# A change to a kernel

A Trainium2 kernel in raw Bass. Each change is traced through the code before it is run; then its result is given, and at the end why.

## The inputs

From the reference program:

~~~python
kernel_name = 'mk_hybrid_d2_jaxref_r8_b9fbe5'
~~~

The reference program's inputs, by name, type and shape:

~~~text
L0_attn_a_x: float32 [16, 256, 128]
L0_attn_a_ln_w: float32 [128]
L0_attn_a_ln_b: float32 [128]
L0_attn_a_w_qkv: float32 [128, 192]
L0_attn_a_w_out: float32 [64, 128]
L0_attn_b_Wg: float32 [128, 128]
L0_attn_b_Wc: float32 [128, 128]
L0_attn_b_w1: float32 [128, 128]
L0_attn_b_w2: float32 [128, 128]
L0_attn_b_w3: float32 [128, 128]
L0_attn_b_ln_w: float32 [128]
L0_attn_b_ffn_w: float32 [128]
L0_ffn_router_w: float32 [160, 128]
L0_ffn_expert_bias: float32 [160]
L0_ffn_w_gate: float32 [160, 64, 128]
L0_ffn_w_down: float32 [160, 128, 64]
L0_ffn_w_gate_shared: float32 [64, 128]
L0_ffn_w_down_shared: float32 [128, 64]
L1_attn_a_W_in: float32 [128, 512]
L1_attn_a_b_in: float32 [512]
L1_attn_a_conv_w: float32 [256, 1, 4]
L1_attn_a_conv_b: float32 [256]
L1_attn_a_A: float32 [256, 16]
L1_attn_a_C: float32 [256, 16]
L1_attn_a_Dp: float32 [256]
L1_attn_a_W_out: float32 [256, 128]
L1_attn_a_b_out: float32 [128]
L1_attn_b_wq: float32 [128, 128]
L1_attn_b_wk: float32 [128, 128]
L1_attn_b_wv: float32 [128, 128]
L1_attn_b_wo: float32 [128, 128]
L1_ffn_W_r: float32 [128, 128]
L1_ffn_W_k: float32 [128, 128]
L1_ffn_W_v: float32 [128, 128]
L1_ffn_mu_r: float32 [128]
L1_ffn_mu_k: float32 [128]
~~~

## The kernel

This version passes the check below. Parts that the changes do not touch are left out, as marked.

~~~python
from contextlib import ExitStack
import concourse.bass as bass
from concourse import mybir
F32 = mybir.dt.float32
BF16 = mybir.dt.bfloat16
I32 = mybir.dt.int32
ACT = mybir.ActivationFunctionType
ALU = mybir.AluOpType
AX = mybir.AxisListType
P = 128
D = 128
SEQ = 256
NSEQ = 16
TOK = NSEQ * SEQ
TILES = TOK // P
TPI = 4
STEPS = TILES // TPI
W = TPI * P
EPS = 1e-5
RMS_EPS = 1e-6
DH = 8
SPLIT = 6 * DH
HROWS = 64
NEG = -1.0e30
START = 2
class Signal:
    def __init__(self, nc, ctx, name, per=1, steps=STEPS, start=START):
        self.sem = ctx.enter_context(nc.semaphore(name))
        self.per, self.steps, self.start = per, steps, start
    def at(self, run, i, c=None):
        return i * self.per + (self.start + run * self.steps * self.per + (self.per if c is None else c))
    def before(self, run, i):
        return self.at(run, i, 0)
    def end(self, run):
        return self.start + (run + 1) * self.steps * self.per
LAYERS = ("cos", "moe", "glru", "moe", "mamba", "ffn", "rope", "ffn")
def program(nc, a):
    ctx = ExitStack()
    with ctx:
# ... lines 40 to 42 left out
        def signal(name, per=1, steps=STEPS, start=START):
            s = Signal(nc, ctx, name, per, steps, start)
            signals.append(s)
            return s
        def semaphore(name):
            return ctx.enter_context(nc.semaphore(name))
        psum = ctx.enter_context(nc.psum_tensor("psum", [P, 8, 512], F32))
        X = sb("X", [P, TILES, D])
# ... lines 51 to 63 left out
        GATHER_AT = ARENA - TPI * 8 * D
        GLRU_AT = GATHER_AT - 7 * W
        arena = sb("arena", [P, ARENA])
        used = [0]
        def view(shape, dt=F32, at=None):
            n = 1
            for k in shape[1:]:
                n *= k
            words = n if dt in (F32, I32) else (n + 1) // 2
            o = used[0] if at is None else at
            used[0] = o + words
            assert used[0] <= ARENA, used[0]
            v = arena[0:shape[0], o:o + words]
            if dt != F32:
                v = v.bitcast(dt)
            if len(shape) > 2:
                names = [f"d{k}" for k in range(len(shape) - 1)]
                v = v.rearrange("p (" + " ".join(names) + ") -> p " + " ".join(names),
                                **{m: k for m, k in zip(names[1:], shape[2:])})
            return v
# ... lines 84 to 96 left out
        def weight(name, shape, dt=F32, src=None):
            t = sb("w_" + name, shape, dt)
            weights.append((t, a[name] if src is None else src))
            return t
# ... lines 101 to 110 left out
            def one(self):
                self.c += 1
                return 1
# ... lines 114 to 119 left out
        def inverse_deviations(pool, i, r, second=None):
            pool.wait_ge(f_mv.sem, f_mv.at(r, i))
            stand(pool)
            scale, offset = (1.0, EPS) if second is None else (1.0 + second, EPS * second)
# ... lines 124 to 133 left out
        used[0] = 0
# ... lines 135 to 169 left out
        def cos_vector(dve, layer):
# ... lines 171 to 204 left out
            def add(i):
                dve.wait_ge(a_y.sem, a_y.at(0, i))
                xs = X[:, bass.ds(i * TPI, TPI), :].rearrange("p t d -> p (t d)")
                dve.tensor_tensor(xs, psum[:, 0, :], xs, ALU.add).then_inc(a_x.sem, 1)
            def step(i, u, first=False, left=STEPS):
                if left >= 1:
                    normal(i + 1)
                if not first:
                    add(i - 1)
                if left >= 3:
                    front(i + 3)
                if left >= 1:
                    keys(i + 1, 1 - u)
                if left >= 2:
                    squares(i + 2)
                divide(i)
# ... lines 221 to 247 left out
        def cos_scalar(act, layer):
# ... lines 249 to 262 left out
            def rows(s):
# ... lines 264 to 275 left out
            def step(i, u, left=STEPS):
                weigh(i, 0)
                weigh(i, 1)
                if left >= 2:
                    tokens(i + 2)
                weigh(i, 2)
                if left >= 2:
                    projected(i + 2)
                if left >= 1:
                    rows(i + 1)
                weigh(i, 3)
                if left >= 1:
                    queries(i + 1, 1 - u)
                if left >= 2:
                    roots(i + 2)
# ... lines 291 to 345 left out
        def weigh_values(pe, n, vp, pr, between=None):
            for half in range(2):
                for kt in range(2):
                    if between is not None and half + kt:
                        between()
                    for r in range(4):
                        lo, hi = (0, 256) if kt == 0 else (128, 256)
                        mm = pe.matmul(psum[32 * r:32 * r + 32, 3, 256 * half + lo:256 * half + hi],
# ... lines 354 to 356 left out
                                       skip_group_check=True, tile_position=(0, 32 * r))
            return mm
        def cos_tensor(pe, layer):
# ... lines 360 to 368 left out
            def transposes(s):
                pe.wait_ge(a_qrows.sem, a_qrows.at(0, s))
                pe.wait_ge(a_krows.sem, a_krows.at(0, s))
                for b in range(2):
                    for k, rows in ((0, Qs), (1, Ks)):
                        if b:
                            done = (a_qt, a_kt)[k]
                            pe.wait_ge(done.sem, done.at(0, s, 1))
                        for c in range(4):
                            for t in range(2):
                                h = (2 * b + t) * 8 + 2 * c
                                mm = pe.transpose(psum_b16(1 + k)[:, c, P * t:P * t + P],
                                                  rows[:, h:h + 2, :].rearrange("p h k -> p (h k)"), identb[:])
                        mm.then_inc(a_tr.sem, 1)
            def scores(i, u, n):
# ... lines 384 to 387 left out
                for r in range(4):
                    b, h = head_of(n, r) // 8, head_of(n, r) % 8
                    c, lo = h // 2, HROWS * (h % 2)
# ... lines 391 to 407 left out
            def step(i, u, first=False, left=STEPS):
                scores(i, u, 0)
                scores(i, u, 1)
                if not first:
                    output(i - 1)
                values(i, u, 0)
                scores(i, u, 2)
                if left >= 2:
                    pe.wait_ge(a_x.sem, a_x.before(0, i))
                    front_tensor(pe, i + 2, layer)
                values(i, u, 1)
                if left >= 2:
                    project(i + 2)
                scores(i, u, 3)
                values(i, u, 2)
                if left >= 1:
                    if left >= 2:
                        pe.wait_ge(a_qkv.sem, a_qkv.at(0, i + 2))
                    transposes(i + 1)
                values(i, u, 3)
# ... lines 428 to 484 left out
        used[0] = GLRU_AT
# ... lines 486 to 518 left out
        def glru_vector(dve, i, run, ahead, between):
# ... lines 520 to 542 left out
            xs = X[:, TPI * i:TPI * i + TPI, :].rearrange("p t d -> p (t d)")
# ... lines 544 to 584 left out
        used[0] = 0
# ... lines 586 to 602 left out
        def ffn_vector(dve, layer):
# ... lines 604 to 606 left out
            def step(i, left=STEPS):
# ... lines 608 to 625 left out
                xs = X[:, bass.ds(i * TPI, TPI), :].rearrange("p t d -> p (t d)")
# ... lines 627 to 647 left out
            def step(i, last):
                act.wait_ge(h_rk.sem, h_rk.at(run, i))
                act.wait_ge(h_mul.sem, h_mul.before(run, i))
                act.wait_ge(h_link.sem, h_link.before(run, i))
                act.activation(R_, psum[:, 1, :], ACT.Sigmoid).then_inc(h_r.sem, 1)
                if not last:
                    tokens(i + 1)
                    previous(i + 1)
# ... lines 656 to 667 left out
            def step(i, last):
                pe.wait_ge(h_mix.sem, h_mix.at(run, i))
                pe.wait_ge(h_r.sem, h_r.before(run, i))
                pe.wait_ge(h_k.sem, h_k.before(run, i))
                for j in range(TPI):
                    s = slice(P * j % SEQ, P * j % SEQ + P)
                    pe.matmul(psum[:, 1, P * j:P * j + P], MIX[:, 0, j // 2, s], wr_t[:], start=True, stop=True)
                pe.matmul(psum[:, 2, :], wk_t[:], MIX[:, 1].rearrange("p b q -> p (b q)"), start=True, stop=True).then_inc(h_rk.sem, 1)
                if not last:
                    front_tensor(pe, i + 1, r)
                pe.wait_ge(h_k.sem, h_k.at(run, i))
                pe.wait_ge(h_mul.sem, h_mul.before(run, i))
                for j in range(TPI):
                    mm = pe.matmul(psum[:, 3, P * j:P * j + P], KK[:, P * j:P * j + P], wv_t[:], start=True, stop=True)
                mm.then_inc(h_v.sem, 1)
# ... lines 683 to 686 left out
        used[0] = 0
        E2 = 2
        STATE = 16
        TAPS = 4
        w_in = weight("w_in", [D, 2 * E2, P])
        b_in = weight("b_in", [P, 2 * E2])
# ... lines 693 to 699 stand in the diff
        XP = view([P, E2, 2, TAPS - 1 + SEQ])
# ... lines 701 to 721 stand in the diff
        m_x = signal("m_x", 2)
        def mamba_vector(dve, layer):
            r = front_run(layer)
            for p in range(UNROLL):
                dve.wait_ge(c_st[p].sem, c_st[p].end(3))
# ... lines 727 to 733 left out
            def step(i, before, after):
                for t in before:
                    sum_rows(dve, t, run)
                convolve(i)
                for t in after:
                    sum_rows(dve, t, run)
# ... lines 740 to 746 stand in the diff
                    if k:
                        dve.wait_ge(m_conv.sem, m_conv.at(0, i, 2 * k))
                    for e in range(E2):
                        if k == 0:
                            ins = dve.tensor_scalar(XCS[:, e], XP[:, e, :, 0:SEQ], conv_w[:, e, 0:1], conv_b[:, e:e + 1], ALU.mult, ALU.add)
# ... lines 752 to 761 stand in the diff
                dve.wait_ge(m_out.sem, m_out.before(0, i))
                ym = lambda e: YM[:, e, :]
                for e in range(E2):
# ... lines 765 to 781 stand in the diff
                act.wait_ge(m_in.sem, m_in.before(0, i))
                act.activation(XT[:], psum[:, 0, :], ACT.Copy).then_inc(f_xt.sem, 1)
                act.wait_ge(m_in.sem, m_in.at(0, i))
                act.wait_ge(m_conv.sem, m_conv.before(0, i))
                for e in range(E2):
# ... lines 787 to 831 stand in the diff
                for e in range(2 * E2):
# ... lines 833 to 846 stand in the diff
                for j in range(TPI):
                    s = slice(P * j, P * j + P)
# ... lines 849 to 857 stand in the diff
        w_qkvt = weight("w_qkvt", [D, 3 * D])
        w_ot = weight("w_ot", [D, D])
        cos = weight("cos", [P, TPI, DH // 2])
        sin = weight("sin", [P, 2, TPI, DH // 2])
# ... lines 862 to 900 left out
        def rope_vector(dve, layer):
# ... lines 902 to 954 left out
            def add(i):
                dve.wait_ge(r_y.sem, r_y.at(0, i))
                xs = X[:, bass.ds(i * TPI, TPI), :].rearrange("p t d -> p (t d)")
                dve.tensor_tensor(xs, psum[:, 0, :], xs, ALU.add).then_inc(r_x.sem, 1)
            def step(i, u, first=False, left=STEPS):
                if left >= 1:
                    largest(i + 1, range(0, 8))
                if not first:
                    add(i - 1)
                if left >= 1:
                    largest(i + 1, range(8, 2 * NH))
                divide(i, 0)
                if left >= 1:
                    largest_rows(i + 1)
                if left >= 2:
                    turn(i + 2)
                divide(i, 1)
                if left >= 2:
                    keys(i + 2, u)
                if left >= 3:
                    front(i + 3)
# ... lines 976 to 993 left out
        def rope_scalar(act, layer):
# ... lines 995 to 1005 left out
            def rows(s):
# ... lines 1007 to 1098 left out
        def rope_tensor(pe, layer):
# ... lines 1100 to 1111 left out
            def transposes(s, k):
# ... lines 1113 to 1125 left out
                b, hh, rows = (k // 4, k // 2 % 2, (QS2, KS2)[k % 2]) if k < 8 else ((k - 8) // 2, k % 2, QS2)
# ... lines 1127 to 1175 left out
                def one():
                    largest(i + 1, 1 - u, [next(heads)])
# ... lines 1178 to 1230 left out
        NE = 160
        TOPK = 8
        INTER = 64
        ROUTED_SCALE = 2.5
        HALVES = 2
        HTILES = TILES // HALVES
        HSTEPS = STEPS // HALVES
        GROUP = 4
        UNROLL = 4
        SLOT_TILES = -(-(TOK * TOPK // HALVES // P + NE) // (GROUP * UNROLL)) * GROUP * UNROLL
        GROUPS = SLOT_TILES // GROUP
        OWN_GROUPS = NE // GROUP
        MORE_GROUPS = GROUPS - OWN_GROUPS
        assert NE % GROUP == 0 and (MORE_GROUPS * GROUP - 1) * P >= TOK * TOPK // HALVES - NE // GROUP * P
# ... lines 1245 to 1251 stand in the diff
        sh_down = weight("sh_down", [INTER, D])
        earlier_tokens = weight("earlier_tokens", [P, P], BF16)
        other_tokens = weight("other_tokens", [P, P], BF16)
        slot_tile = weight("slot_tile", [P, GROUP])
        onesb = sb("onesb", [P, P], BF16)
# ... lines 1257 to 1263 stand in the diff
        C9 = sb("C9", [P, TPI, TOPK + 1])
        SLOTS = sb("SLOTS", [P, TILES, TOPK], I32)
        WEIGHTS = sb("WEIGHTS", [P, TILES, TOPK])
# ... lines 1267 to 1271 left out
        used[0] = 0
        MASK = view([P, TILES, NE], BF16)
        PROB = view([P, TPI, NE])
        REST = view([P, TPI, NE])
# ... lines 1276 to 1282 stand in the diff
        OWN_END = view([P, NE])
        OWN = view([P, NE])
        DELTA = view([P, NE])
        OVER = view([P, TPI, NE])
# ... lines 1287 to 1289 left out
        EXT = view([P, W])
        STATS = view([P, HTILES, 6])
        MV = view([P, HTILES, 2])
# ... lines 1293 to 1301 stand in the diff
        GATHERED = view([P, TPI, TOPK, D])
        cleared = semaphore("cleared")
        blocked = semaphore("blocked")
# ... lines 1305 to 1324 left out
        o_own = semaphore("o_own")
# ... lines 1326 to 1330 left out
        s_slotm = signal("s_slotm", 1, TILES)
        s_slot = signal("s_slot", 14)
        s_idx = signal("s_idx")
        d_rows = [[signal(f"d_rows{h}{j}", 16 * TOPK, HSTEPS, start=0) for j in range(TPI)] for h in range(HALVES)]
# ... lines 1335 to 1342 stand in the diff
        c_h = signal("c_h", UNROLL, GSTEPS)
        c_he = signal("c_he", UNROLL, GSTEPS)
        c_y = signal("c_y", UNROLL, GSTEPS)
        c_ysb = signal("c_ysb", UNROLL, GSTEPS)
        def route_stats(dve, run, h):
            for t in range(HTILES):
                dve.bn_stats(STATS[:, t, :], X[:, HTILES * h + t, :]).then_inc(e_stat.sem, 1)
# ... lines 1350 to 1367 left out
        def route_vector(dve, run, i, last, between):
# ... lines 1369 to 1413 left out
            xs = X[:, TPI * i:TPI * i + TPI, :].rearrange("p t d -> p (t d)")
# ... lines 1415 to 1427 left out
        def slots(dve, run, h):
# ... lines 1429 to 1432 left out
            dve.tensor_scalar(COUNT, COUNT, -1, None, ALU.add).then_inc(link.sem, link.one())
# ... lines 1434 to 1440 left out
            dve.tensor_tensor_scan(INCL, ones_row[:], NTILES, 0.0, ALU.mult, ALU.add).then_inc(link.sem, link.one())
# ... lines 1442 to 1448 left out
            dve.tensor_scalar(DELTA, DELTA, float(P), float(NE * P), ALU.mult, ALU.add).then_inc(link.sem, link.one())
            dve.tensor_scalar(EXPERT_COL[:], EXPERT_COL[:], NE - 1.0, None, ALU.min).then_inc(o_col.sem, 1)
            dve.wait_ge(link.sem, link.so_far())
            dve.tensor_tensor(DELTA, DELTA, OWN_END, ALU.subtract).then_inc(link.sem, link.one())
            dve.wait_ge(o_row.sem, o_row.at(run, h))
# ... lines 1454 to 1475 stand in the diff
                                   0.0, ALU.mult, ALU.add).then_inc(link.sem, link.one())
            dve.wait_ge(link.sem, link.so_far())
            dve.tensor_tensor(PLACED, PLACED, MASK[:, TPI * i:TPI * i + TPI, :], ALU.mult).then_inc(link.sem, link.one())
# ... lines 1479 to 1484 left out
            dve.scalar_tensor_tensor(SLOT[:].rearrange("p t k -> p (t k)"), S8[:, 0:TPI * TOPK], -1.0, S8[:, 1:TPI * TOPK + 1],
                                     ALU.add, ALU.subtract).then_inc(link.sem, link.one())
            dve.wait_ge(link.sem, link.so_far())
            dve.tensor_scalar(IN_TILE[:], SLOT[:], P - 1, 2, ALU.bitwise_and, ALU.logical_shift_left).then_inc(link.sem, link.one())
            dve.tensor_scalar(TILE_OF[:], SLOT[:], 7, GROUP - 1, ALU.logical_shift_right, ALU.bitwise_and).then_inc(link.sem, link.one())
            dve.wait_ge(link.sem, link.so_far())
            dve.tensor_tensor(IN_TILE[:], IN_TILE[:], TILE_OF[:], ALU.bitwise_or).then_inc(link.sem, link.one())
            dve.tensor_scalar(SLOT[:], SLOT[:], ~(GROUP * P - 1), None, ALU.bitwise_and).then_inc(link.sem, link.one())
# ... lines 1493 to 1509 stand in the diff
            dve.wait_ge(g_rows[j].sem, g_rows[j].at(run, i))
            for k in range(TOPK):
                if k:
                    dve.wait_ge(g_sum.sem, g_sum.at(run, t, k))
                dve.scalar_tensor_tensor(X[:, t, :], GATHERED[:, j, k], WEIGHTS[:, t, k:k + 1], X[:, t, :], ALU.mult, ALU.add).then_inc(g_sum.sem, 1)
# ... lines 1515 to 1519 left out
        def dispatch(pool, run, h):
            for t in range(HTILES * h, HTILES * h + HTILES):
                pool.wait_ge(e_xn.sem, e_xn.at(run, t // TPI))
                pool.wait_ge(s_idx.sem, s_idx.at(run, t // TPI))
# ... lines 1524 to 1527 left out
        def gather(pool, run, h):
            for p in range(UNROLL):
                pool.wait_ge(c_st[p].sem, c_st[p].end(HALVES * run + h))
# ... lines 1531 to 1536 left out
        def route_scalar(act, run, h):
# ... lines 1538 to 1544 left out
            for i in range(HSTEPS * h, HSTEPS * h + HSTEPS):
# ... lines 1546 to 1549 left out
                act.activation(PROB, PROB, ACT.Sigmoid).then_inc(e_prob.sem, 1)
# ... lines 1551 to 1554 left out
                act.activation(HT, psum[0:INTER, 3, :], ACT.Copy).then_inc(e_ht.sem, 1)
        def rows_of_group(dram, g):
            return dram[bass.ds(g * (GROUP * P), GROUP * P), :].rearrange("(s q) d -> s q d", q=GROUP)
        def experts_scalar(act, run, h):
            hr = HALVES * run + h
            def load(g):
                if hr or g >= UNROLL:
                    act.wait_ge(c_tr.sem, c_tr.at(hr, 0, g - UNROLL + 1))
                act.dma_start(XSB[:, g % UNROLL], rows_of_group(slot_rows[h], GROUP_ORDER[g])).then_inc(c_ld[g % UNROLL].sem, 16)
            def transposed(g):
                act.wait_ge(c_tr.sem, c_tr.at(hr, 0, g + 1))
                act.wait_ge(c_h.sem, c_h.at(hr, 0, g - 1))
                act.activation(XSBT[:, g % UNROLL], psum[:, g % 2, :], ACT.Copy).then_inc(c_xt.sem, 1)
                if g + UNROLL < GROUPS:
                    load(g + UNROLL)
# ... lines 1570 to 1576 stand in the diff
            for j in range(TPI):
                act.wait_ge(d_rows[h][j].sem, d_rows[h][j].end(run))
# ... lines 1579 to 1589 left out
                    store(g - 1)
            store(GROUPS - 1)
# ... lines 1592 to 1607 stand in the diff
                if hr or g >= UNROLL:
                    sp.wait_ge(c_y.sem, c_y.at(hr, 0, g - UNROLL + 1))
                if n < OWN_GROUPS:
# ... lines 1611 to 1647 left out
        def count(pe, run, h):
            pe.wait_ge(e_mask.sem, e_mask.at(run, HSTEPS * h + HSTEPS - 1))
# ... lines 1650 to 1658 left out
        def rank(pe, run, t):
            if t % HTILES:
                pe.wait_ge(s_slotm.sem, s_slotm.at(run, t - 1))
                pe.matmul(psum[:, 7, 0:NE], other_tokens[:], MASK[:, t - 1, :], start=False, stop=True, skip_group_check=True)
# ... lines 1663 to 1705 stand in the diff
            pass
        def middle_vector(dve):
# ... lines 1708 to 1710 left out
            for h in range(HALVES):
                route_half(dve, 0, h, nothing)
# ... lines 1713 to 1730 stand in the diff
                if run:
                    break
                def sums(i):
                    def one(k):
                        if k < len(SUMS[i]):
                            sum_rows(dve, HTILES + SUMS[i][k], 0)
                    return one
                def places(i):
                    def two(k):
                        q = i - GLRU_AHEAD + 1
# ... lines 1741 to 1746 stand in the diff
                    return two
                glru_front(dve, 0, 0)
                for i in range(GLRU_AHEAD):
                    glru_vector(dve, i, 0, i < GLRU_AHEAD - 1, sums(i))
                route_half(dve, 1, 0, lambda i: sum_rows(dve, TILES - 6 + i, 0))
# ... lines 1752 to 1757 stand in the diff
                route_half(dve, 1, 1, nothing)
# ... lines 1759 to 1764 stand in the diff
            for h in range(HALVES):
                experts_scalar(act, 0, h)
# ... lines 1767 to 1774 left out
        def middle_gpsimd(pool):
            pool.wait_ge(cleared, 16 * HALVES)
# ... lines 1777 to 1837 left out
        def _(sp):
            for s in signals:
                if s.start:
                    sp.sem_inc(s.sem, s.start)
            sp.sem_inc(primed, 1)
            for t, src in weights[:FIRST_WEIGHTS]:
                sp.dma_start(t[:], src).then_inc(loaded, 16)
# ... lines 1845 to 1860 stand in the diff
            mamba_sync(sp, 4)
            sp.wait_ge(phase_done, ENGINES * barriers(len(LAYERS)))
            sp.dma_start(a["out"].rearrange("(t p) d -> p t d", p=P), X[:]).then_inc(stored, 16)
            sp.wait_ge(stored, 16)
# ... lines 1865 to 1933 left out
def layout(inputs):
# ... lines 1935 to 1943 left out
    inner = w("w_out").shape[0]
# ... lines 1945 to 1956 left out
    expert_w = np.zeros((experts, D, width + D), np.float32)
# ... lines 1958 to 1960 left out
    earlier = (np.arange(P)[:, None] < np.arange(P)[None, :])
# ... lines 1962 to 1980 left out
    rows = (np.arange(D // DH)[:, None] * DH + order[None]).reshape(-1)
# ... lines 1982 to 2007 left out
~~~

## The check

Each version is built for the chip and then run in the instruction-level simulator with its race detector on. The run must end, and the outputs must be finite and agree with the reference within bounds. A version can fail by a data race, a semaphore race, a deadlock, NaN or inf, wrong values, a read of memory that it has not written, or a refusal by the build. The simulator fills memory that was never written with NaN and refuses most reads of bytes that still belong to an earlier tile.

## Change 1, to the kernel above

~~~diff
--- before.py
+++ after.py
@@ -693,7 +693,6 @@
         conv_w = weight("conv_w", [P, E2, TAPS])
         conv_b = weight("conv_b", [P, E2])
         m_a = weight("m_a", [P, E2, STATE])
-        m_ct = weight("m_ct", [STATE, E2, P])
         m_d = weight("m_d", [P, E2])
         m_wo = weight("m_wo", [P, E2, D])
         m_bo = weight("m_bo", [P, D])
@@ -701,21 +700,22 @@
         XCS = view([P, E2, 2, SEQ])
         XC = view([P, E2, TOK])
         Z = view([P, E2, TOK])
-        U16 = view([STATE, NSEQ, SEQ])
+        HALF = NSEQ // 2
         U = view([P, 2, SEQ])
         H = view([P, 2, SEQ])
-        H16 = view([STATE, NSEQ, SEQ])
+        A_AT = view([P, HALF, E2, P])
+        C_AT = view([P, HALF, E2, P])
+        B_HALF = view([P, 2 * E2])
         YM = view([P, E2, W])
-        HALF = NSEQ // 2
+        assert used[0] <= GLRU_AT
         m_zero = semaphore("m_zero")
         m_in = signal("m_in")
         m_xp = signal("m_xp", 4)
         m_conv = signal("m_conv", 8)
         m_u_ps = signal("m_u_ps")
-        m_u = signal("m_u")
-        m_spread = semaphore("m_spread")
+        m_at = semaphore("m_at")
+        m_ct = semaphore("m_ct")
         m_h = [semaphore(f"m_h{g}") for g in range(2)]
-        m_gather = semaphore("m_gather")
         m_y_ps = signal("m_y_ps")
         m_ym = signal("m_ym", 4)
         m_out = signal("m_out")
@@ -740,7 +740,8 @@
                 if i < STEPS - 1:
                     front(i + 1)
             def convolve(i):
-                dve.wait_ge(m_u_ps.sem, m_u_ps.before(0, i))
+                if i:
+                    dve.wait_ge(m_u_ps.sem, m_u_ps.before(0, i))
                 dve.wait_ge(m_xc.sem, m_xc.before(0, i))
                 dve.wait_ge(m_xp.sem, m_xp.at(0, i, 2))
                 for k in range(TAPS):
@@ -752,10 +753,19 @@
                         else:
                             ins = dve.scalar_tensor_tensor(XCS[:, e], XP[:, e, :, k:k + SEQ], conv_w[:, e, k:k + 1], XCS[:, e], ALU.mult, ALU.add)
                         ins.then_inc(m_conv.sem, 1)
+            def spread_out():
+                dve.memset(C_AT, 0.0).then_inc(m_at, 1)
+                dve.memset(A_AT, 0.0).then_inc(m_at, 1)
+                dve.tensor_scalar(B_HALF, b_in[:], 0.5, None, ALU.mult).then_inc(m_at, 1)
+                dve.wait_ge(m_at, 2)
+                for q in range(HALF):
+                    dve.tensor_copy(A_AT[:, q, :, STATE * q:STATE * q + STATE], m_a[:]).then_inc(m_at, 1)
+            spread_out()
             front(0)
-            for i in range(STEPS - 2):
-                step(i, [TILES // 2 + 2 * i], [TILES // 2 + 2 * i + 1])
-            step(STEPS - 2, [TILES - 4, TILES - 3], [TILES - 2, TILES - 1])
+            for i in range(HSTEPS):
+                step(i, [], [TILES // 2 + i])
+            for i in range(HSTEPS, STEPS - 1):
+                step(i, [TPI * i + TPI, TPI * i + TPI + 1], [TPI * i + TPI + 2, TPI * i + TPI + 3])
             step(STEPS - 1, [], [])
             with dve.Fori(0, STEPS) as i:
                 dve.wait_ge(m_y_ps.sem, m_y_ps.at(0, i))
@@ -765,17 +775,18 @@
                     dve.scalar_tensor_tensor(ym(e), XC[:, e, bass.ds(i * W, W)], m_d[:, e:e + 1], psum[:, 1 + e, :], ALU.mult, ALU.add).then_inc(m_ym.sem, 1)
                 for e in range(E2):
                     dve.wait_ge(m_ym.sem, m_ym.at(0, i, e + 1))
-                    dve.tensor_tensor(ym(e), ym(e), Z[:, e, bass.ds(i * W, W)], ALU.mult).then_inc(m_ym.sem, 1)
+                    dve.scalar_tensor_tensor(ym(e), Z[:, e, bass.ds(i * W, W)], 1.0, ym(e), ALU.add, ALU.mult).then_inc(m_ym.sem, 1)
                 xt = X[:, bass.ds(i * TPI, TPI), :]
                 dve.tensor_tensor(xt, xt, m_bo[:].unsqueeze(1).broadcast_to([P, TPI, D]), ALU.add).then_inc(m_x.sem, 1)
                 dve.wait_ge(m_x.sem, m_x.at(0, i, 1))
                 dve.wait_ge(m_out.sem, m_out.at(0, i))
                 xs = X[:, bass.ds(i * TPI, TPI), :].rearrange("p t d -> p (t d)")
-                dve.tensor_tensor(xs, psum[:, 3, :], xs, ALU.add).then_inc(m_x.sem, 1)
+                dve.scalar_tensor_tensor(xs, psum[:, 3, :], 0.5, xs, ALU.mult, ALU.add).then_inc(m_x.sem, 1)
         m_xc = signal("m_xc")
         def mamba_scalar(act, layer):
             r = front_run(layer)
             act.wait_ge(m_zero, 1)
+            act.wait_ge(m_at, 3)
             def step(i):
                 deviations(act, i, r, ln_eps[:, 0:1])
                 act.wait_ge(f_xt_ps.sem, f_xt_ps.at(r, i))
@@ -787,45 +798,35 @@
                     act.activation(XP[:, e, :, TAPS - 1:], psum[:, 1 + e, :].rearrange("p (b q) -> p b q", b=2),
                                    ACT.Identity, bias=b_in[:, e:e + 1]).then_inc(m_xp.sem, 1)
                 for e in range(E2):
-                    act.activation(Z[:, e, bass.ds(i * W, W)], psum[:, 1 + E2 + e, :], ACT.Sigmoid, bias=b_in[:, E2 + e:E2 + e + 1]).then_inc(m_xp.sem, 1)
+                    act.activation(Z[:, e, bass.ds(i * W, W)], psum[:, 1 + E2 + e, :], ACT.Tanh, scale=0.5, bias=B_HALF[:, E2 + e:E2 + e + 1]).then_inc(m_xp.sem, 1)
                 act.wait_ge(m_conv.sem, m_conv.at(0, i))
                 act.activation(XC[:, :, bass.ds(i * W, W)], XCS.rearrange("p e b q -> p e (b q)"), ACT.Copy).then_inc(m_xc.sem, 1)
-                act.wait_ge(m_u_ps.sem, m_u_ps.at(0, i))
-                act.activation(U16[:, bass.ds(i * 2, 2), :], psum[0:STATE, 5, :].rearrange("p (b q) -> p b q", b=2), ACT.Copy).then_inc(m_u.sem, 1)
             def recur(g, first, last):
                 for t in range(first, last):
                     if t == 0:
-                        act.wait_ge(m_spread, 16 * HALF * (g + 1))
+                        act.wait_ge(m_u_ps.sem, m_u_ps.at(0, HSTEPS * g + HSTEPS - 1))
+                        act.activation(U[:, g, :], psum[:, 5 + g, 0:SEQ], ACT.Copy).then_inc(m_h[g], 1)
+                        act.wait_ge(m_h[g], 1)
                         act.activation(H[:, g, 0:1], U[:, g, 0:1], ACT.Tanh).then_inc(m_h[g], 1)
                     else:
-                        act.wait_ge(m_h[g], t)
+                        act.wait_ge(m_h[g], t + 1)
                         act.activation(H[:, g, t:t + 1], U[:, g, t:t + 1], ACT.Tanh, bias=H[:, g, t - 1:t]).then_inc(m_h[g], 1)
-            with act.Fori(0, STEPS // 2) as i:
+            with act.Fori(0, HSTEPS) as i:
                 step(i)
-            part = SEQ // (STEPS // 2)
-            for k in range(STEPS // 2):
-                step(STEPS // 2 + k)
-                recur(0, part * k, part * k + part)
+            t = 0
+            for k, steps in enumerate((64, 96, 96)):
+                step(HSTEPS + k)
+                recur(0, t, t + steps)
+                t += steps
+            step(STEPS - 1)
             recur(1, 0, SEQ)
         def mamba_sync(sp, layer):
-            def spread(g):
-                sp.wait_ge(m_u.sem, m_u.at(0, (g + 1) * STEPS // 2 - 1))
-                if g:
-                    sp.wait_ge(m_spread, 16 * HALF)
-                for s in range(HALF):
-                    sp.dma_start(U[STATE * s:STATE * s + STATE, g, :], U16[:, HALF * g + s, :]).then_inc(m_spread, 16)
-            def collect(g):
-                sp.wait_ge(m_h[g], SEQ)
-                for s in range(HALF):
-                    sp.dma_start(H16[:, HALF * g + s, :], H[STATE * s:STATE * s + STATE, g, :]).then_inc(m_gather, 16)
-            spread(0)
-            spread(1)
-            collect(0)
-            sp.wait_ge(m_gather, 16 * HALF)
-            collect(1)
+            sp.wait_ge(m_at, 1)
+            for q in range(HALF):
+                sp.dma_start(C_AT[STATE * q:STATE * q + STATE, q], a["m_ct"]).then_inc(m_ct, 16)
         def mamba_tensor(pe, layer):
             r = front_run(layer)
-            with pe.Fori(0, STEPS) as i:
+            for i in range(STEPS):
                 front_tensor(pe, i, r)
                 pe.wait_ge(f_xt.sem, f_xt.at(r, i))
                 pe.wait_ge(m_xp.sem, m_xp.before(0, i))
@@ -833,14 +834,19 @@
                     mm = pe.matmul(psum[:, 1 + e, :], w_in[:, e, :], XT[:], start=True, stop=True)
                 mm.then_inc(m_in.sem, 1)
                 pe.wait_ge(m_conv.sem, m_conv.at(0, i))
-                pe.wait_ge(m_u.sem, m_u.before(0, i))
-                for e in range(E2):
-                    mm = pe.matmul(psum[0:STATE, 5, :], m_a[:, e, :], XCS[:, e].rearrange("p b q -> p (b q)"), start=(e == 0), stop=(e == E2 - 1))
+                pe.wait_ge(m_at, 3 + HALF)
+                for b in range(2):
+                    q = 2 * (i % HSTEPS) + b
+                    for e in range(E2):
+                        mm = pe.matmul(psum[:, 5 + i // HSTEPS, 0:SEQ], A_AT[:, q, e, :], XCS[:, e, b, :], start=(q == e == 0),
+                                       stop=(q == HALF - 1 and e == E2 - 1), skip_group_check=True)
                 mm.then_inc(m_u_ps.sem, 1)
             def output(i):
                 pe.wait_ge(m_ym.sem, m_ym.before(0, i))
                 for e in range(E2):
-                    mm = pe.matmul(psum[:, 1 + e, :], m_ct[:, e, :], H16[:, bass.ds(i * 2, 2), :].rearrange("p b q -> p (b q)"), start=True, stop=True)
+                    for b in range(2):
+                        mm = pe.matmul(psum[:, 1 + e, SEQ * b:SEQ * b + SEQ], C_AT[:, 2 * (i % HSTEPS) + b, e, :], H[:, i // HSTEPS, :],
+                                       start=True, stop=True, skip_group_check=True)
                 mm.then_inc(m_y_ps.sem, 1)
                 pe.wait_ge(m_ym.sem, m_ym.at(0, i))
                 pe.wait_ge(m_x.sem, m_x.before(0, i))
@@ -849,9 +855,10 @@
                     for e in range(E2):
                         mm = pe.matmul(psum[:, 3, s], YM[:, e, s], m_wo[:, e, :], start=(e == 0), stop=(e == E2 - 1), skip_group_check=True)
                 mm.then_inc(m_out.sem, 1)
+            pe.wait_ge(m_ct, 16 * HALF)
             for g in range(2):
-                pe.wait_ge(m_gather, 16 * HALF * (g + 1))
-                with pe.Fori(g * STEPS // 2, (g + 1) * STEPS // 2) as i:
+                pe.wait_ge(m_h[g], SEQ + 1)
+                for i in range(g * HSTEPS, (g + 1) * HSTEPS):
                     output(i)
         used[0] = 0
         NH = 16
@@ -1245,7 +1252,8 @@
         GROUP_ORDER = sorted(range(GROUPS), key=lambda n: (n + 0.5) / OWN_GROUPS if n < OWN_GROUPS else (n - OWN_GROUPS + 0.5) / MORE_GROUPS)
         GSTEPS = GROUPS // UNROLL
         assert GROUPS % UNROLL == 0 and GROUPS <= P
-        EW = INTER + D // 2
+        EW = INTER + D
+        OWN_W = GROUP * (INTER + D // 2)
         router_t = weight("router_t", [D, NE])
         e_bias = weight("e_bias", [P, NE])
         sh_gate = weight("sh_gate", [D, INTER])
@@ -1257,7 +1265,8 @@
         zeros = sb("zeros", [P, 512])
         slot_rows = [nc.dram_tensor(f"slot_rows{h}", (SLOT_TILES * P, D), F32).ap() for h in range(HALVES)]
         slot_results = [nc.dram_tensor(f"slot_results{h}", (SLOT_TILES * P, D), F32).ap() for h in range(HALVES)]
-        expert_blocks = nc.dram_tensor("expert_blocks", (P, NE * EW), F32).ap()
+        expert_blocks = nc.dram_tensor("expert_blocks", (NE * P, EW), F32).ap()
+        own_blocks = nc.dram_tensor("own_blocks", (P, OWN_GROUPS * OWN_W), F32).ap()
         M8 = sb("M8", [P, TPI, TOPK])
         SUM = sb("SUM", [P, TPI])
         S8 = sb("S8", [P, TPI * TOPK + 1])
@@ -1276,7 +1285,7 @@
         SG = view([P, TPI * INTER])
         HE = view([P, TPI * INTER])
         HT = view([INTER, W])
-        SLOTM = view([P, TPI, NE])
+        SLOTM = view([P, HTILES, NE])
         COUNT = view([P, NE], I32)
         NTILES = view([P, NE])
         INCL = view([P, NE])
@@ -1293,9 +1302,8 @@
         RSTD = view([P, HTILES])
         XSB = view([P, UNROLL, GROUP, D])
         EWB = view([P, UNROLL, GROUP, EW])
-        GATES = view([P, UNROLL, GROUP, 2, INTER])
         XSBT = view([P, UNROLL, GROUP * P])
-        HEB = view([P, 2, GROUP * P])
+        HEB = view([P, 2, GROUP // 2 * P])
         YSB = view([P, UNROLL, GROUP, D])
         assert used[0] <= GLRU_AT
         used[0] = GATHER_AT
@@ -1335,8 +1343,9 @@
         g_rows = [signal(f"g_rows{j}", 16 * TOPK, start=0) for j in range(TPI)]
         g_sum = signal("g_sum", TOPK, TILES, start=START + TPI * TOPK)
         c_ld = [signal(f"c_ld{p}", 16, GSTEPS) for p in range(UNROLL)]
-        c_ew = [signal(f"c_ew{p}", 16 * GROUP, GSTEPS) for p in range(UNROLL)]
-        c_twice = signal("c_twice", UNROLL, GSTEPS)
+        OWN_IN = [sum(GROUP_ORDER[g] < OWN_GROUPS for g in range(p, GROUPS, UNROLL)) for p in range(UNROLL)]
+        c_own = [signal(f"c_own{p}", 16, OWN_IN[p]) for p in range(UNROLL)]
+        c_more = [signal(f"c_more{p}", 16 * GROUP, GSTEPS - OWN_IN[p]) for p in range(UNROLL)]
         c_st = [signal(f"c_st{p}", 16, GSTEPS) for p in range(UNROLL)]
         c_tr = signal("c_tr", UNROLL, GSTEPS)
         c_xt = signal("c_xt", UNROLL, GSTEPS)
@@ -1454,22 +1463,18 @@
             dve.tensor_copy(EXPERT[:, h].rearrange("p g q -> p q g"), psum[0:1, 4, :].rearrange("p (q g) -> p q g", q=GROUP)[:, :, 0:MORE_GROUPS]).then_inc(o_expert.sem, 1)
             link.close()
         def place(dve, run, t):
-            j = t % TPI
             dve.wait_ge(s_a.sem, s_a.at(run, t))
-            if j == 0:
-                dve.wait_ge(s_idx.sem, s_idx.before(run, t // TPI))
-            dve.scalar_tensor_tensor(SLOTM[:, j], psum[:, 7, 0:NE], 1.0, MASK[:, t, :], ALU.add, ALU.mult).then_inc(s_slotm.sem, 1)
-            if j == TPI - 1:
-                rows_of_slots(dve, run, t // TPI)
+            dve.scalar_tensor_tensor(SLOTM[:, t % HTILES], psum[:, 7, 0:NE], 1.0, MASK[:, t, :], ALU.add, ALU.mult).then_inc(s_slotm.sem, 1)
         def rows_of_slots(dve, run, i):
             link = Order(s_slot, run, i)
+            placed = SLOTM[:, TPI * (i % HSTEPS):TPI * (i % HSTEPS) + TPI]
             every = lambda row: row.unsqueeze(1).broadcast_to([P, TPI, NE])
             dve.wait_ge(s_slotm.sem, s_slotm.at(run, TPI * i + TPI - 1))
-            dve.tensor_tensor(OVER, SLOTM, every(OWN_END), ALU.is_gt).then_inc(link.sem, link.one())
+            dve.tensor_tensor(OVER, placed, every(OWN_END), ALU.is_gt).then_inc(link.sem, link.one())
             dve.wait_ge(link.sem, link.so_far())
             dve.tensor_tensor(OVER, OVER, every(DELTA), ALU.mult).then_inc(link.sem, link.one())
             dve.wait_ge(link.sem, link.so_far())
-            dve.tensor_tensor(OVER, SLOTM, OVER, ALU.add).then_inc(link.sem, link.one())
+            dve.tensor_tensor(OVER, placed, OVER, ALU.add).then_inc(link.sem, link.one())
             dve.wait_ge(link.sem, link.so_far())
             stand(dve)
             dve.tensor_tensor_scan(PLACED.rearrange("p t e -> p (t e)"), ones_row[:, 0:1].broadcast_to([P, TPI * NE]), OVER.rearrange("p t e -> p (t e)"),
@@ -1493,17 +1498,13 @@
             dve.wait_ge(link.sem, link.so_far())
             dve.tensor_tensor(SLOTS[:, TPI * i:TPI * i + TPI, :], SLOT[:], IN_TILE[:], ALU.bitwise_or).then_inc(s_idx.sem, 1)
             link.close()
-        def gates_twice(dve, run, h, g):
-            p, hr = g % UNROLL, HALVES * run + h
-            dve.wait_ge(c_ew[p].sem, c_ew[p].at(hr, g // UNROLL))
-            dve.tensor_copy(GATES[:, p], EWB[:, p, :, 0:INTER].unsqueeze(2).broadcast_to([P, GROUP, 2, INTER])).then_inc(c_twice.sem, 1)
         def results_out(dve, run, h, g):
             p, hr = g % UNROLL, HALVES * run + h
             dve.wait_ge(c_y.sem, c_y.at(hr, 0, g + 1))
             dve.wait_ge(c_st[p].sem, c_st[p].before(hr, g // UNROLL))
             first = 3 + 2 * (g % 2)
-            dve.tensor_copy(YSB[:, p].rearrange("p q (h d) -> p h q d", h=2),
-                            psum[:, first:first + 2, 0:256].rearrange("p h (q d) -> p h q d", q=GROUP)).then_inc(c_ysb.sem, 1)
+            dve.tensor_copy(YSB[:, p].rearrange("p (c h) d -> p h c d", h=2),
+                            psum[:, first:first + 2, 0:256].rearrange("p h (c d) -> p h c d", c=2)).then_inc(c_ysb.sem, 1)
         def sum_rows(dve, t, run):
             j, i = t % TPI, t // TPI
             dve.wait_ge(e_w.sem, e_w.at(run, i))
@@ -1570,7 +1571,7 @@
             def gated(g):
                 act.wait_ge(c_h.sem, c_h.at(hr, 0, g + 1))
                 act.wait_ge(c_y.sem, c_y.at(hr, 0, g - 1))
-                act.activation(HEB[:, g % 2], psum[:, 2 + 5 * (g % 2), :], ACT.Silu).then_inc(c_he.sem, 1)
+                act.activation(HEB[:, g % 2], psum[:, 2 + 5 * (g % 2), 0:256], ACT.Silu).then_inc(c_he.sem, 1)
             def store(g):
                 act.wait_ge(c_ysb.sem, c_ysb.at(hr, 0, g + 1))
                 act.dma_start(rows_of_group(slot_results[h], GROUP_ORDER[g]), YSB[:, g % UNROLL]).then_inc(c_st[g % UNROLL].sem, 16)
@@ -1592,16 +1593,14 @@
         def experts_sync(sp, run, h):
             hr = HALVES * run + h
             def own_weights(n, p):
-                for part in range(GROUP):
-                    rows = slice(P // GROUP * part, P // GROUP * (part + 1))
-                    sp.dma_start(EWB[rows, p].rearrange("p q c -> p (q c)"), expert_blocks[rows, GROUP * EW * n:GROUP * EW * (n + 1)]).then_inc(c_ew[p].sem, 16)
+                sp.dma_start(EWB[:, p, :].rearrange("p q c -> p (q c)")[:, 0:OWN_W], own_blocks[:, OWN_W * n:OWN_W * (n + 1)]).then_inc(c_own[p].sem, 16)
             def more_weights(n, p):
                 stand(sp)
                 _, experts = nc.values_load_multi_w_load_instructions(
                     EXPERT[0:1, h, n, :], engines=[sp.engine], min_val=0, max_val=NE - 1,
                     skip_runtime_bounds_check_because="EXPERT counts at most NE experts and is clamped to NE - 1 where it is made")
                 for q, e in zip(range(GROUP), experts):
-                    sp.dma_start(EWB[:, p, q], expert_blocks[:, bass.ds(e * EW, EW)]).then_inc(c_ew[p].sem, 16)
+                    sp.dma_start(EWB[:, p, q], expert_blocks[bass.ds(e * P, P), :]).then_inc(c_more[p].sem, 16)
             sp.wait_ge(o_expert.sem, o_expert.at(run, h))
             for g in range(GROUPS):
                 n, p = GROUP_ORDER[g], g % UNROLL
@@ -1663,43 +1662,56 @@
             pe.matmul(psum[:, 7, 0:NE], earlier_tokens[:], MASK[:, t, :], start=False, stop=True, skip_group_check=True).then_inc(s_a.sem, 1)
         def experts_tensor(pe, run, h):
             hr = HALVES * run + h
-            def transposes(g, p):
-                pe.wait_ge(c_ld[p].sem, c_ld[p].at(hr, g))
-                pe.wait_ge(c_xt.sem, c_xt.at(hr, g, p - 1))
+            def transposes(g):
+                p = g % UNROLL
+                pe.wait_ge(c_ld[p].sem, c_ld[p].at(hr, g // UNROLL))
+                pe.wait_ge(c_xt.sem, c_xt.at(hr, 0, g - 1))
                 for q in range(GROUP):
                     mm = pe.transpose(psum[:, p % 2, P * q:P * q + P], XSB[:, p, q], ident[:])
                 mm.then_inc(c_tr.sem, 1)
-            def inner(g, p):
-                pe.wait_ge(c_twice.sem, c_twice.at(hr, g, p + 1))
-                pe.wait_ge(c_xt.sem, c_xt.at(hr, g, p + 1))
-                pe.wait_ge(c_he.sem, c_he.at(hr, g, p - 1))
+            def gate_of(g, q):
+                if GROUP_ORDER[g] < OWN_GROUPS:
+                    at = 2 * D * (q // 2) + INTER * (q % 2)
+                    return EWB[:, g % UNROLL].rearrange("p q c -> p (q c)")[:, at:at + INTER]
+                return EWB[:, g % UNROLL, q, 0:INTER]
+            def down_of(g, q):
+                lo = INTER * (q % 2)
+                if GROUP_ORDER[g] < OWN_GROUPS:
+                    at = 2 * D * (q // 2) + 2 * INTER
+                    return EWB[lo:lo + INTER, g % UNROLL].rearrange("p q c -> p (q c)")[:, at:at + D]
+                return EWB[lo:lo + INTER, g % UNROLL, q, INTER:EW]
+            def inner(g):
+                p = g % UNROLL
+                before = sum((GROUP_ORDER[k] < OWN_GROUPS) for k in range(p, g, UNROLL))
+                if GROUP_ORDER[g] < OWN_GROUPS:
+                    pe.wait_ge(c_own[p].sem, c_own[p].at(hr, before))
+                else:
+                    pe.wait_ge(c_more[p].sem, c_more[p].at(hr, g // UNROLL - before))
+                pe.wait_ge(c_xt.sem, c_xt.at(hr, 0, g + 1))
+                pe.wait_ge(c_he.sem, c_he.at(hr, 0, g - 1))
                 for q in range(GROUP):
-                    mm = pe.matmul(psum[:, 2 + 5 * (p % 2), P * q:P * q + P], GATES[:, p, q].rearrange("p a c -> p (a c)"),
-                                   XSBT[:, p, P * q:P * q + P], start=True, stop=True, skip_group_check=True)
+                    o, lo = P * (q // 2), INTER * (q % 2)
+                    mm = pe.matmul(psum[lo:lo + INTER, 2 + 5 * (p % 2), o:o + P], gate_of(g, q), XSBT[:, p, P * q:P * q + P],
+                                   start=True, stop=True, skip_group_check=True, tile_position=(0, lo))
                 mm.then_inc(c_h.sem, 1)
-            def results(g, p):
-                pe.wait_ge(c_he.sem, c_he.at(hr, g, p + 1))
-                pe.wait_ge(c_ysb.sem, c_ysb.at(hr, g, p - 1))
+            def results(g):
+                p = g % UNROLL
+                pe.wait_ge(c_he.sem, c_he.at(hr, 0, g + 1))
+                pe.wait_ge(c_ysb.sem, c_ysb.at(hr, 0, g - 1))
                 for q in range(GROUP):
-                    for half in range(2):
-                        lo = INTER * half
-                        mm = pe.matmul(psum[:, 3 + 2 * (p % 2) + half, INTER * q:INTER * q + D // 2], HEB[lo:lo + INTER, p % 2, P * q:P * q + P],
-                                       EWB[lo:lo + INTER, p, q, INTER:], start=True, stop=True, skip_group_check=True, tile_position=(lo, 0))
+                    c, lo = P * (q // 2), INTER * (q % 2)
+                    mm = pe.matmul(psum[:, 3 + 2 * (p % 2) + q % 2, c:c + P], HEB[lo:lo + INTER, p % 2, c:c + P],
+                                   down_of(g, q), start=True, stop=True, skip_group_check=True, tile_position=(lo, 0))
                 mm.then_inc(c_y.sem, 1)
-            transposes(0, 0)
-            transposes(0, 1)
-            inner(0, 0)
-            with pe.Fori(0, GSTEPS - 1) as g:
-                for p in range(UNROLL):
-                    transposes(g + (p + 2) // UNROLL, (p + 2) % UNROLL)
-                    inner(g + (p + 1) // UNROLL, (p + 1) % UNROLL)
-                    results(g, p)
-            for p in range(UNROLL):
-                if p < UNROLL - 2:
-                    transposes(GSTEPS - 1, p + 2)
-                if p < UNROLL - 1:
-                    inner(GSTEPS - 1, p + 1)
-                results(GSTEPS - 1, p)
+            transposes(0)
+            transposes(1)
+            inner(0)
+            for g in range(GROUPS):
+                if g + 2 < GROUPS:
+                    transposes(g + 2)
+                if g + 1 < GROUPS:
+                    inner(g + 1)
+                results(g)
         GLRU_AHEAD = 4
         SUMS = ((0, 1), (2, 3, 4), (5, 6), (7, 8, 9))
         def nothing(*_):
@@ -1713,18 +1725,14 @@
                 slots(dve, 0, h)
                 for t in range(HTILES * h, HTILES * h + HTILES):
                     place(dve, 0, t)
+                    if h == 0 and t % TPI == TPI - 1 or t == HTILES + TPI - 1:
+                        rows_of_slots(dve, 0, t // TPI)
             for run in range(HALVES):
-                for g in range(2):
-                    gates_twice(dve, run, 0, g)
                 for g in range(GROUPS):
-                    if g + 2 < GROUPS:
-                        gates_twice(dve, run, 0, g + 2)
                     results_out(dve, run, 0, g)
-                for g in range(2):
-                    gates_twice(dve, run, 1, g)
+                    if g % 4 == 1 and g // 4 < HSTEPS - 1:
+                        rows_of_slots(dve, run, HSTEPS + 1 + g // 4)
                 for g in range(GROUPS):
-                    if g + 2 < GROUPS:
-                        gates_twice(dve, run, 1, g + 2)
                     results_out(dve, run, 1, g)
                     if g % 4 == 1 and 0 <= g // 4 - 1 < HTILES:
                         sum_rows(dve, g // 4 - 1, run)
@@ -1741,6 +1749,8 @@
                         if q < HSTEPS and k < 2:
                             place(dve, 1, TPI * q + 2 * k)
                             place(dve, 1, TPI * q + 2 * k + 1)
+                            if k:
+                                rows_of_slots(dve, 1, q)
                         if q == 1 and k == 2:
                             sum_rows(dve, TILES - 2, 0)
                             sum_rows(dve, TILES - 1, 0)
@@ -1752,6 +1762,7 @@
                 slots(dve, 1, 0)
                 for t in range(TPI):
                     place(dve, 1, t)
+                rows_of_slots(dve, 1, 0)
                 glru_front(dve, GLRU_AHEAD, 0)
                 for i in range(GLRU_AHEAD, STEPS):
                     glru_vector(dve, i, 0, i < STEPS - 1, places(i))
@@ -1759,6 +1770,8 @@
                 slots(dve, 1, 1)
                 for t in range(HTILES, TILES):
                     place(dve, 1, t)
+                    if t == HTILES + TPI - 1:
+                        rows_of_slots(dve, 1, HSTEPS)
         def middle_scalar(act):
             for h in range(HALVES):
                 route_scalar(act, 0, h)
@@ -1845,16 +1858,21 @@
             for t, src in weights[FIRST_WEIGHTS:]:
                 sp.dma_start(t[:], src).then_inc(loaded_all, 16)
             sp.wait_ge(loaded, 16 * (FIRST_WEIGHTS + 1))
-            whole = a["expert_w"].rearrange("(e p) c -> p e c", p=P)
-            block_of = expert_blocks.rearrange("p (e c) -> p e c", c=EW)
-            sp.dma_start(block_of[:, :, 0:INTER], whole[:, :, 0:INTER]).then_inc(blocked, 16)
-            for half in range(2):
-                sp.dma_start(block_of[INTER * half:INTER * half + INTER, :, INTER:], whole[0:INTER, :, INTER + D // 2 * half:INTER + D // 2 * (half + 1)]).then_inc(blocked, 16)
+            whole = a["expert_w"].rearrange("(e p) c -> e p c", p=P)
+            block_of = expert_blocks.rearrange("(e p) c -> e p c", p=P)
+            sp.dma_start(block_of[:, 0:INTER], whole[:, 0:INTER]).then_inc(blocked, 16)
+            sp.dma_start(block_of[:, INTER:, 0:INTER], whole[:, INTER:, 0:INTER]).then_inc(blocked, 16)
+            sp.dma_start(block_of[:, INTER:, INTER:], whole[:, 0:INTER, INTER:]).then_inc(blocked, 16)
+            own_of = own_blocks.rearrange("p (n c) -> p n c", c=2 * D)
+            pair_of = a["expert_w"].rearrange("(n u p) c -> u p n c", u=2, p=P)
+            for u in range(2):
+                sp.dma_start(own_of[:, :, INTER * u:INTER * (u + 1)], pair_of[u, :, :, 0:INTER]).then_inc(blocked, 16)
+                sp.dma_start(own_of[INTER * u:INTER * (u + 1), :, 2 * INTER:], pair_of[u, 0:INTER, :, INTER:]).then_inc(blocked, 16)
             sp.wait_ge(constants, 14)
             for h in range(2):
                 sp.dma_start(slot_rows[h].rearrange("(p r) d -> p (r d)", p=P).rearrange("p (n z) -> p n z", z=512),
                              zeros[:].unsqueeze(1).broadcast_to([P, SLOT_TILES * D // 512, 512])).then_inc(cleared, 16)
-            sp.wait_ge(blocked, 48)
+            sp.wait_ge(blocked, 16 * 7)
             for run in range(2):
                 for h in range(2):
                     experts_sync(sp, run, h)
~~~

### Trace

1. Hunks in order.
   - Mamba weights and views: `m_ct` changes from weight to semaphore. `U16` and `H16` go. `A_AT`, `C_AT`, `B_HALF` and an assert arrive, and `m_u`, `m_spread`, `m_gather` go.
   - Mamba DVE: `spread_out`, the first `m_u_ps` wait dropped, new `sum_rows` spread, gate as `(Z+1)*ym`, factor 0.5 at bank 3.
   - Mamba ACT: Tanh for Z, `U` copied from bank 5 or 6, recurrence chunks 64/96/96, then `step(STEPS - 1)`.
   - Mamba SP: eight loads of `C_AT`. Mamba PE: unrolled, accumulation in banks 5 and 6, `output` reads `C_AT` and `H`.
   - MoE: `EW` 128 to 192, `own_blocks`, `SLOTM` with 16 tiles, `GATES` gone, `HEB` halved, `c_ew`/`c_twice` replaced by `c_own`/`c_more`.
   - `place` and `rows_of_slots` split, `results_out` column order, `HEB` from 256 columns, PE `inner`/`results` rewritten with tile positions, DVE call schedule.
   - SP start-up: seven block copies, wait `16 * 7`.

2. Constants: TILES=32, STEPS=8, HSTEPS=4, HALF=8. `q = 2 * (i % HSTEPS) + b` gives 0..7 over four steps, matching `A_AT`'s eight blocks. Mamba views total 1036+1024+8192+8192+512+512+2048+2048+4+1024 = 24592 words. ARENA is in an unseen line, so the assert cannot be summed. The old views took 28684 words. In the expert section the net change is +1920 (`SLOTM`) +1024 (`EWB`) -2048 -512 = +384 words; that total is not printed.

3. Are `A_AT` and `C_AT` written before their reads? DVE issues memset C (`m_at` 1), memset A (2), `B_HALF` (3), waits for 2, then eight copies reach 11. PE waits `3 + HALF` = 11, ACT waits 3. SP waits 1, which only the C memset can give, since DVE is FIFO. PE waits `m_ct` at 128, all eight DMAs of 16. The eight DMAs share one semaphore, but only the full sum is awaited. Each copy is [P,2,16] into [P,2,16], as `m_a` is. The old expert data beneath is released by the DVE waits on `c_st[p].end(3)`.

4. Bank 5 accumulation: step 0, b=0, e=0 has start true, all later matmuls through step 3 false; the start flag clears the bank once, and columns 0:256 are the same each time. Steps 4..7 do this in bank 6. ACT copies `psum[:, 5]` after `m_u_ps.at(0, 3)`, while PE is on bank 6. `front_tensor`'s banks are in unseen lines. XCS reuse: `convolve(1)` waits for `m_u_ps.before(0,1)`; at i=0 there is no earlier reader in the layer.

5. Recurrence: the copy makes `m_h[g]` 1, t=0 waits 1 and makes 2, t=1 waits 2, t=255 waits 256 and makes 257. PE waits `SEQ + 1` = 257. Chunks sum to 64+96+96 = 256, so half 0 ends after `step(6)`. Then come `step(7)` and `recur(1, 0, SEQ)`. No cycle: `step(7)` needs PE's step 7, which PE reaches without `m_h`.

6. The removed waits were also fences. Before, recur(0) ended with a chunk after `step(7)`, so the old `m_gather` wait stood behind every ACT read of `step(7)`. Does `m_h[0] >= 257` still cover them? It does not: that value is reached before ACT issues `step(7)`. What remains must order ACT's last reads of banks 1 to 4 with `output(0)`.

7. Banks 1 and 2: ACT `step(7)` reads them into XP, raising `m_xp` by 2. `convolve(7)` waits `m_xp.at(0, i, 2)`, and PE waits `m_conv.at(0, 7)` before its last U matmuls. `output(0)` follows, so its writes to `psum[:, 1 + e, ...]` are ordered.

8. Bank 3: ACT `step(7)` then runs `act.activation(Z[:, e, ...], psum[:, 1 + E2 + e, :], ACT.Tanh, ...)`, e=0 reading bank 3, e=1 bank 4, counts 3 and 4 of `m_xp`. `output(0)` writes `psum[:, 3, s]` after `m_ym.before(0,0)`, `m_ym.at(0,0)` and `m_x.before(0,0)`. The `before` waits are met by the start value.
   - `m_ym.at(0,0)` comes from DVE's output loop, whose waits ahead of it are `m_y_ps.at(0,0)` (PE), `m_out.before(0,0)` (start value) and `m_ym` (itself).
   - DVE's earlier `convolve(7)` waits `m_xc.before(0,7)`, i.e. ACT's `step(6)`, and only count 2 of `m_xp`.
   - PE's own `m_xp.before(0, 7)` covers `step(6)` as well.
   No printed wait reaches counts 3 or 4 of step 7 before PE writes bank 3. The first wait beyond it is `m_h[1]`, ahead of `output(4)`.

9. Does any other chain help? The `XC` copy of `step(7)` follows the Z activations and raises `m_xc`, but nobody waits for that value before output(0). Z columns read by DVE at i=0..3 belong to steps 0..3, complete before `m_h[0]`; Z of steps 4..7 are behind `m_h[1]`. So data in Z is fine, yet the bank 3 read by ACT and the write by PE are unordered. The Trainium skill's PSUM page says two engines on one bank and quadrant must be kept apart by semaphores, as the hardware does not arbitrate. In time the Z read would usually finish during the eight convolution operations, so values would probably survive; the ordering is still absent.

10. Start-up copies: `block_of` is filled by rows 0:64 in full, rows 64: columns 0:64, rows 64: columns 64:. `own_of` has 40*512/256 = 80 pairs, gates in 0:128 for all partitions, downs in 128:256 for each half. Seven DMAs, 112. `gate_of(g,3)` is at 256+64; `down_of(g,3)` at 256+128, partitions 64:128. Both agree with the layout.

11. Expert PE: `inner` puts q odd on partitions 64:128 with `tile_position=(0, 64)`; `results` row tile 0 goes to bank 3 or 5, row tile 64 to bank 4 or 6, so row tiles never share a bank. `results_out` maps q = 2c + h, the same split. `c_own` at slot p counts own groups before g, and reuse of `EWB` waits for `c_y` four groups back.

12. Slots: `rows_of_slots` for half 1 runs i=4 in routing, then g=1,5,9 give 5,6,7. `SLOTM` has 16 tiles and holds them; `DELTA` is rewritten only by the next `slots`, which only reads `OWN_END`. Run 1 gives 0, then q=1..3 before `slots(dve, 1, 1)`. Dispatch of half 1 is fed during experts of half 0, so no cycle appears. The gate algebra, sigmoid(x) = 0.5(1+tanh(x/2)), matches the 0.5 applied at bank 3.

13. Weighing: the unordered pair on PSUM bank 3, ACT's Z read in mamba `step(7)` against PE's `output(0)`, follows from printed lines and from the recurrence finishing before the last step. A detector that goes by ordering should report it. The unseen ARENA total is the smaller risk of a build refusal. The forecast is a data race.

Verdict before the run: it fails with a data race (chance of passing: 12 in 100).

### Result

The version failed with a data race.

~~~text
PsumBankConflict: PSUM bank conflict (core 0): PE WRITE(psum) and the earlier Activation READ(psum) both use PSUM bank 3, partitions 0-31, and nothing orders them: the earlier instruction is Activation instruction #1692 and engine PE is only synchronized with Activation instructions through #1691.
Prior Instruction I-16169 : ACT Activation out=[dt.float32@arena_set+13836:[[40704, 128], [1, 512]]] in=[dt.float32@psum_set+1536:[[4096, 128], [1, 512]], dt.float32@arena_set+23566:[[40704, 128], [1, 1]], 0.5, 0] func=ActivationFunctionType.Tanh  update:S[m_xp]++1
Current Instruction I-29116 :  PE Matmult wait:S[m_x]>=2 out=[dt.float32@psum_set+1536:[[4096, 128], [1, 128]]] in=[dt.float32@w_m_wo_set:[[256, 128], [1, 128]], dt.float32@arena_set+23568:[[40704, 128], [1, 128]]] start_tensor_calc=True stop_tensor_calc=False tile_size=(128, 128) tile_position=(0, 0) 
~~~

## Trying a fix

Step 8, with step 6, found it: the Tanh in the message reads `psum_set+1536`, bank 3, and is instruction #1692; the PE Matmult writes the same bank after `m_x>=2`, ordered only through #1691. PE must wait for `m_xp.at(0, STEPS - 1)`, 34, before `output(0)`.

~~~diff
--- before.py
+++ after.py
@@ -857,4 +857,5 @@
                 mm.then_inc(m_out.sem, 1)
             pe.wait_ge(m_ct, 16 * HALF)
+            pe.wait_ge(m_xp.sem, m_xp.at(0, STEPS - 1))
             for g in range(2):
                 pe.wait_ge(m_h[g], SEQ + 1)
~~~

ACT raises `m_xp` four times a step, so 2 + 8 * 4 = 34 covers both Z reads of `step(7)`, banks 3 and 4. No cycle arises: `step(7)` needs only PE's step 7, issued before the new wait. No space is added. Banks 1 and 2 were already ordered. A second fault in the output phase or a wrong value could still show, since the run stopped there, but the printed counts agree, so a pass is likely. Chance of passing: 88 in 100.

The patched version passed the check.

The run confirms that the build, the race detector and the output values now pass; it was not run on a chip. The patch cures the fault. It gives up overlap of `output(0)`'s matmuls into banks 1 and 2 with ACT's last Z reads; the wait could stand before the first bank 3 write. "needs only PE's step 7" is false: ACT also waits for DVE through `m_conv.before(0, i)`, though DVE's part does not depend on `output(0)` either.

## Why change 1 failed

The deciding rule is that two engines which use one PSUM bank and quadrant need a semaphore between them; the Trainium skill's PSUM page gives it. Before the change `recur(0, ...)` had its last chunk after step 7, so `m_h` at SEQ, then `collect(0)` and `m_gather`, covered the read.

That page says a real overlap raises an error and corrupts data. On a chip eight convolutions and `output(0)`'s first matmuls stand between, so an overlap is unlikely but not excluded (not run).

The trace in hindsight. The forecast was right. Steps 6 to 9 decided it, and they hold. The view sum 24592 agrees with the message: B_HALF + 2 at 23566 and YM at 23568. The printed row of 40704 words also closes the open ARENA doubt for the mamba views: GLRU_AT is 40704 - 4096 - 3584 = 33024. Steps 4 and 12 leaned on left-out lines for `front_tensor`'s banks and the dispatch order; the patched version carries both unchanged and passed. Step 9's timing estimate stays not run.

To carry over. When a long chunk of work is moved ahead of the last step on one engine, list which accesses of that step its completion semaphore used to cover. For each PSUM bank that another engine uses next, find a wait, direct or through a third engine, that reaches the increment of the last access or the increment on a later compute instruction or drain of the same engine.
